# A change to a kernel

A Trainium2 kernel in Tile for eight cores. Each change is traced through the code before it is run; then its result is given, and at the end why.

## The inputs

From the reference program:

~~~python
kernel_name = 'mk_adaln_d1_jaxref_r8_79fd5a'
_drawn_inputs = setup_float32
def setup_float32(seed: int=0):
    np.random.seed(seed)
    _w = jnp.asarray
    def _L0_attn_setup():
        import jax, jax.numpy as jnp
        import numpy as np
        B, S, E = (2, 256, 128)
        H, W_SIZE = (16, 128)
        D = E // H
        key = jax.random.key(0)
        ks = jax.random.split(key, 7)
        std = 1.0 / np.sqrt(E)
        return {'x': jax.random.normal(ks[0], (B, S, E), dtype=jnp.float32), 'Wq': jax.random.normal(ks[1], (E, E), dtype=jnp.float32) * std, 'bq': jax.random.normal(ks[2], (E,), dtype=jnp.float32) * std, 'Wk': jax.random.normal(ks[3], (E, E), dtype=jnp.float32) * std, 'bk': jax.random.normal(ks[4], (E,), dtype=jnp.float32) * std, 'Wv': jax.random.normal(ks[5], (E, E), dtype=jnp.float32) * std, 'bv': jax.random.normal(ks[6], (E,), dtype=jnp.float32) * std}
    _L0_attn_in = _L0_attn_setup()
    def _L0_ffn_setup():
        import jax, jax.numpy as jnp
        import numpy as np
        D_MODEL = 128
        N_EXPERTS = 8
        TOP_K = 2
        FFN_HIDDEN = 4 * D_MODEL
        key = jax.random.key(0)
        ks = jax.random.split(key, 6)
        def xavier(k, shape):
            fan_in, fan_out = (shape[-2], shape[-1])
            lim = jnp.sqrt(6.0 / (fan_in + fan_out))
            return jax.random.uniform(k, shape, jnp.float32, -lim, lim)
        x = jax.random.normal(ks[0], (4, 256, D_MODEL), jnp.float32)
        w_gate = xavier(ks[1], (N_EXPERTS, D_MODEL))
        W1 = xavier(ks[2], (N_EXPERTS, D_MODEL, FFN_HIDDEN))
        b1 = jnp.zeros((N_EXPERTS, FFN_HIDDEN), jnp.float32)
        W2 = xavier(ks[3], (N_EXPERTS, FFN_HIDDEN, D_MODEL))
        b2 = jnp.zeros((N_EXPERTS, D_MODEL), jnp.float32)
        return {'x': x, 'w_gate': w_gate, 'W1': W1, 'b1': b1, 'W2': W2, 'b2': b2}
    _L0_ffn_in = _L0_ffn_setup()
    _L0_c = _w((lambda *s: np.random.randn(*s).astype(np.float32) * 0.05)(32, 128))
    _L0_wmod = _w((lambda *s: np.random.randn(*s).astype(np.float32) * 0.05)(128, 6 * 128) * 128 ** (-0.5))
    _d = {'L0_attn_x': _L0_attn_in['x'], 'L0_attn_Wq': _L0_attn_in['Wq'], 'L0_attn_bq': _L0_attn_in['bq'], 'L0_attn_Wk': _L0_attn_in['Wk'], 'L0_attn_bk': _L0_attn_in['bk'], 'L0_attn_Wv': _L0_attn_in['Wv'], 'L0_attn_bv': _L0_attn_in['bv'], 'L0_ffn_w_gate': _L0_ffn_in['w_gate'], 'L0_ffn_W1': _L0_ffn_in['W1'], 'L0_ffn_b1': _L0_ffn_in['b1'], 'L0_ffn_W2': _L0_ffn_in['W2'], 'L0_ffn_b2': _L0_ffn_in['b2'], 'L0_c': _L0_c, 'L0_wmod': _L0_wmod}
    _x0 = _d['L0_attn_x']
    _d['L0_attn_x'] = jax.random.normal(jax.random.fold_in(jax.random.key(0), 1), (32, 256, 128), dtype=_x0.dtype)
    del _x0
    return _d
def setup_float32(seed=0):
    import zlib
    import numpy as np
    out = dict(_drawn_inputs(seed))
    spreads = {'L0_ffn_b1': (0.0, 0.764), 'L0_ffn_b2': (0.0, 0.611)}
    factors = {'L0_attn_bq': 8.0, 'L0_attn_bk': 8.0, 'L0_attn_bv': 8.0}
    for name, (base, spread) in spreads.items():
        noise = np.random.default_rng([zlib.crc32(name.encode()), seed]).standard_normal(out[name].shape)
        drawn = base * np.exp(spread * noise) if base else spread * noise
        out[name] = jnp.asarray(drawn.astype(out[name].dtype))
    for name, factor in factors.items():
        out[name] = (out[name] * factor).astype(out[name].dtype)
    return out
def setup_inputs():
    return {k: jnp.asarray(v).astype(jnp.bfloat16) for k, v in setup_float32(0).items()}
~~~

## The kernel

This version passes the check below.

~~~python
import concourse.bass as bass
from concourse import mybir
from concourse.bass import MemoryType
F32 = mybir.dt.float32
BF16 = mybir.dt.bfloat16
I32 = mybir.dt.int32
ALU = mybir.AluOpType
ACTF = mybir.ActivationFunctionType
ENG = mybir.EngineType
AXX = mybir.AxisListType.X
NB = 4
S = 256
E = 128
H = 16
D = 8
NX = 8
HC = 4
SCALE = float(D) ** -0.5
LIMIT = 128
def input_shard_spec():
    shard = ("core_a", "core_b", "hbm")
    return {"L0_attn_x": (shard, None, None), "L0_c": (shard, None)}
def kernel(tc, ins, outs):
    nc = tc.nc
    x, out = ins["L0_attn_x"], outs[0]
    with (
        tc.sbuf_pool(name="const", bufs=1) as cp,
        tc.sbuf_pool(name="work", bufs=2) as wp,
        tc.sbuf_pool(name="probs", bufs=12) as pp,
        tc.sbuf_pool(name="gel", bufs=10) as gp,
        tc.tile_pool(name="dr", bufs=1, space=MemoryType.DRAM) as dp,
        tc.psum_pool(name="ps_s", bufs=3) as ps_s,
        tc.psum_pool(name="ps_o", bufs=1) as ps_o,
        tc.psum_pool(name="ps_t", bufs=1) as ps_t,
    ):
        xn = cp.tile([128, 2, NB, E], BF16, name="xn")
        xr = cp.tile([128, NB, 2, E], BF16, name="xr")
        c_sb = cp.tile([NB, E], BF16, name="c_sb")
        wq_sb = cp.tile([128, 3, E], BF16, name="wq_sb")
        wmod_sb = cp.tile([128, 6, E], BF16, name="wmod_sb")
        w1_sb = cp.tile([128, NX, 512], BF16, name="w1_sb")
        w2_sb = cp.tile([128, NX * HC, E], BF16, name="w2_sb")
        b1_sb = cp.tile([NX * HC, 128], BF16, name="b1_sb")
        b2_sb = cp.tile([NX, E], BF16, name="b2_sb")
        wg_sb = cp.tile([NX, E], BF16, name="wg_sb")
        bq16 = cp.tile([16, D], BF16, name="bq16")
        bk4 = cp.tile([4, 32], BF16, name="bk4")
        bv1 = cp.tile([1, E], BF16, name="bv1")
        xv = x.rearrange("b (i p) e -> i p b e", p=128)
        nc.sync.dma_start(out=xn[:, 0], in_=xv[0])
        nc.scalar.dma_start(out=c_sb[:], in_=ins["L0_c"][:, :])
        nc.scalar.dma_start(out=wmod_sb[:], in_=ins["L0_wmod"].rearrange("k (n e) -> k n e", n=6))
        for i, n, t in ((1, "k", bk4), (0, "q", bq16), (2, "v", bv1)):
            nc.sync.dma_start(out=t[:], in_=ins["L0_attn_b" + n].rearrange("(g d) -> g d", d=t.shape[1]))
            nc.sync.dma_start(out=wq_sb[:, i, :], in_=ins["L0_attn_W" + n][:, :])
        nc.sync.dma_start(out=xn[:, 1], in_=xv[1])
        nc.sync.dma_start(out=xr[:], in_=x.rearrange("b (p r) e -> p b r e", r=2))
        nc.sync.dma_start(out=wg_sb[:], in_=ins["L0_ffn_w_gate"][:, :])
        nc.sync.dma_start(out=b1_sb[:], in_=ins["L0_ffn_b1"].rearrange("e (h p) -> (e h) p", p=128))
        nc.sync.dma_start(out=b2_sb[:], in_=ins["L0_ffn_b2"][:, :])
        ident = cp.tile([128, 128], BF16, name="ident")
        nc.gpsimd.memset(ident[:], 0.0)
        nc.gpsimd.affine_select(out=ident[:], in_=ident[:], pattern=[[-1, 128]], compare_op=ALU.not_equal, fill=1.0, base=0, channel_multiplier=1)
        warm = cp.tile([128, 512], BF16, name="warm")
        nc.vector.memset(warm[:], 0.0)
        scr = cp.tile([128, 1], F32, name="scr")
        nc.scalar.activation(scr[:], warm[:, 0:1], ACTF.Exp)
        wqr = cp.tile([128, 16, 4, D], BF16, name="wqr")
        wkv = cp.tile([128, 2, E], BF16, name="wkv")
        e16 = cp.tile([16, 16, 64], BF16, name="e16")
        nc.vector.memset(e16[:], 0.0)
        nc.gpsimd.affine_select(out=e16[:], in_=e16[:], pattern=[[-1, 16], [0, 64]], compare_op=ALU.not_equal, fill=1.0, base=0, channel_multiplier=1)
        half8 = cp.tile([128, 8], F32, name="half8")
        nc.vector.memset(half8[:], -0.5)
        ones1 = cp.tile([128, 1], BF16, name="ones1")
        nc.vector.memset(ones1[:], 1.0)
        qT = cp.tile([128, S, H], BF16, name="qT")
        kT = cp.tile([128, S, H], BF16, name="kT")
        v_sb = [cp.tile([128, NB, 8, 2, 32], BF16, name="v_sb%d" % i) for i in range(2)]
        for t in v_sb:
            nc.vector.memset(t[:], 0.0)
            nc.vector.memset(t[:, :, :, :, 8:9], 1.0)
        ones_r = cp.tile([1, 128], BF16, name="ones_r")
        nc.vector.memset(ones_r[:], 1.0)
        mask4 = cp.tile([128, 4], F32, name="mask4")
        nc.vector.tensor_reduce(mask4[:], ident[:].rearrange("p (c g d) -> p g c d", c=4, d=D), mybir.AxisListType.XY, ALU.add)
        m01 = cp.tile([128, 2, S], F32, name="m01")
        ms = tc.manual_schedule(engines={ENG.PE, ENG.Activation, ENG.DVE, ENG.Pool})
        ms.__enter__()
        in_s = [True]
        def tps(dtype=F32, shape=(128, 512), name="t"):
            if in_s[0]:
                return ps_s.tile(list(shape), dtype, name=name, tag="s")
            return ps_t.tile(list(shape), dtype, name=name, tag="t")
        def dummy(n, ap):
            for _ in range(n):
                nc.tensor.matmul(ap, warm[:, 0:128], warm[:], start=True, stop=True)
        warm_ps = ps_o.tile([128, 512], F32, name="warm_ps", tag="o")
        dummy(5, warm_ps[:])
        pc = tps(BF16, (128, 8), name="p_c")
        nc.tensor.transpose(pc[:, 0:NB], c_sb[:], ident[0:NB, 0:NB])
        th_ = cp.tile([128, NB], F32, name="th_")
        nc.scalar.activation(th_[:], pc[:, 0:NB], ACTF.Tanh, scale=0.5)
        silu2 = cp.tile([128, NB], BF16, name="silu2")
        def stats2(srcs, tag):
            n = len(srcs)
            st = wp.tile([128, n, 6], F32, name="st", tag="st" + tag)
            mv = wp.tile([128, n, 2], F32, name="mv", tag="mv" + tag)
            rs = wp.tile([128, n], F32, name="rs", tag="rs" + tag)
            for i, s in enumerate(srcs):
                nc.vector.bn_stats(st[:, i, :], s)
            for i in range(n):
                nc.vector.bn_aggr(mv[:, i, :], st[:, i, :])
            nc.vector.tensor_scalar(rs[:], mv[:, :, 1], 1e-5, None, ALU.add)
            return mv, rs
        def rsqrt(rs):
            n = rs.shape[1]
            nc.gpsimd.tensor_tensor(rs[:], rs[:], half8[:, 0:n], ALU.pow)
        def weight_T(i):
            p = tps(BF16, (128, 128), name="p_w")
            nc.tensor.transpose(p[:], wq_sb[:, i, :], ident[:])
            return p
        dummy(3, warm_ps[:])
        pk = weight_T(1)
        nc.scalar.copy(wkv[:, 0], pk[:])
        pq = weight_T(0)
        nc.scalar.copy(wqr[:], pq[:].rearrange("p (g d) -> p g d", d=D)[:, :, None, :].to_broadcast([128, 16, 4, D]))
        ln0 = []
        for k in range(2):
            ln0.append(stats2([xn[:, 0, b, :] for b in (2 * k, 2 * k + 1)], "a%d" % k))
            rsqrt(ln0[k][1])
            if k == 0:
                nc.vector.scalar_tensor_tensor(silu2[:], th_[:], 1.0, pc[:, 0:NB], ALU.add, ALU.mult)
        pm = tps(F32, (128, 6, NB), name="pm")
        for n in range(6):
            nc.tensor.matmul(pm[:, n, :], wmod_sb[:, n, :], silu2[:], start=True, stop=True)
        dummy(2, warm_ps[:])
        mod = cp.tile([128, 6, NB], F32, name="mod")
        bsp = cp.tile([128, 16], F32, name="bsp")
        bkd = cp.tile([128, 4], F32, name="bkd")
        bqp = cp.tile([16, 16, D], BF16, name="bqp")
        bkp = cp.tile([4, 4, 32], BF16, name="bkp")
        def bias_pad():
            nc.vector.tensor_copy(bqp[:], bq16[:][:, None, :].to_broadcast([16, 16, D]))
            nc.vector.tensor_copy(bkp[:], bk4[:][:, None, :].to_broadcast([4, 4, 32]))
        def bias_setup():
            pbs = tps(F32, (128, 32), name="p_bs")
            nc.tensor.matmul(pbs[:, 0:4], bkp[:].rearrange("g c d -> g (c d)"), ident[0:4, 0:4], start=True, stop=True)
            nc.tensor.matmul(pbs[:, 16:32], bqp[:].rearrange("g c d -> g (c d)"), ident[0:16, 0:16], start=True, stop=True)
            nc.vector.tensor_copy(bkd[:], pbs[:, 0:4])
            nc.vector.tensor_copy(bsp[:], pbs[:, 16:32])
        def late_consts():
            nc.gpsimd.memset(m01[:], 1.0)
            nc.gpsimd.affine_select(out=m01[:], in_=m01[:], pattern=[[-1, 2], [1, S]], compare_op=ALU.is_ge, fill=0.0, base=128, channel_multiplier=-2)
            nc.gpsimd.affine_select(out=m01[:], in_=m01[:], pattern=[[1, 2], [-1, S]], compare_op=ALU.is_gt, fill=0.0, base=128, channel_multiplier=2)
        hT = cp.tile([128, NB, S], BF16, name="hT")
        def ln1_z(th, k, mv, rs):
            z = wp.tile([128, 2, E], BF16, name="z1", tag="z1%d" % k)
            for i in range(2):
                nc.vector.tensor_scalar(z[:, i, :], xn[:, th, 2 * k + i, :], mv[:, i, 0:1], rs[:, i : i + 1], ALU.subtract, ALU.mult)
            return z
        def ln1_T(z):
            p = tps(BF16, (128, 2, 128), name="p_z")
            for i in range(2):
                nc.tensor.transpose(p[:, i, :], z[:, i, :], ident[:])
            return p
        def ln1_evac(th, k, p, act):
            for i in range(2):
                b = 2 * k + i
                dst = hT[:, b, th * 128 : th * 128 + 128]
                if act:
                    nc.scalar.activation(dst, p[:, i, :], ACTF.Identity, scale=mod[:, 1, b : b + 1], bias=mod[:, 0, b : b + 1])
                else:
                    nc.vector.tensor_scalar(dst, p[:, i, :], mod[:, 1, b : b + 1], mod[:, 0, b : b + 1], ALU.mult, ALU.add)
        z0 = ln1_z(0, 0, *ln0[0])
        nc.vector.tensor_scalar(mod[:], pm[:], 0.5, None, ALU.mult)
        nc.vector.tensor_scalar(mod[:, 1::3, :], mod[:, 1::3, :], 1.0, None, ALU.add)
        bias_pad()
        z1 = ln1_z(0, 1, *ln0[1])
        in_s[0] = False
        warm_alt = ps_s.tile([128, 512], F32, name="warm_alt", tag="s")
        pq0 = [ps_t.tile([128, 8, 64], F32, name="p_q0", tag="t"), ps_o.tile([128, 8, 64], F32, name="p_q1", tag="o")]
        in_s[0] = True
        def rows(ch, q):
            if ch < 2:
                return hT[:, q, ch * 64 : ch * 64 + 64]
            return hT[:, 2 * (ch - 2) + q % 2, 128 + (q // 2) * 64 : 192 + (q // 2) * 64]
        def bias_mm(p, gh):
            for c in range(4):
                nc.tensor.matmul(p[32 * c : 32 * c + 32].rearrange("p g t -> p (g t)"), bqp[:, 0:4].rearrange("g c d -> g (c d)"), e16[:, gh * 8 : gh * 8 + 8, :].rearrange("p g t -> p (g t)"), start=True, stop=False)
        def q_mm(p, ch, gh, first):
            for gi in range(8):
                for q in range(4):
                    nc.tensor.matmul(p[32 * q : 32 * q + 32, gi, :], wqr[:, gh * 8 + gi].rearrange("p a d -> p (a d)"), rows(ch, q), start=first, stop=first or gi == 7)
        def q_out(p, ch, gh, act):
            dst = qT[:, ch * 64 : ch * 64 + 64, gh * 8 : gh * 8 + 8].rearrange("p t g -> p g t")
            if act:
                nc.scalar.copy(dst, p)
            else:
                nc.vector.tensor_tensor(dst, p, bsp[:, gh * 8 : gh * 8 + 8][:, :, None].to_broadcast([128, 8, 64]), ALU.add)
        def q_chunk(ch, gh):
            p = tps(F32, (128, 8, 64), name="p_q")
            q_mm(p, ch, gh, True)
            q_out(p[:], ch, gh, False)
        def k_chunk(ch):
            p = tps(F32, (128, 4, 64), name="p_k")
            for G in range(4):
                for q in range(4):
                    nc.tensor.matmul(p[32 * q : 32 * q + 32, G, :], wkv[:, 0, G * 32 : G * 32 + 32], rows(ch, q), start=True, stop=True)
            for G in range(4):
                nc.vector.scalar_tensor_tensor(
                    kT[:, ch * 64 : ch * 64 + 64, G * 4 : G * 4 + 4], p[:, G, :, None].to_broadcast([128, 64, 4]), bkd[:, G : G + 1],
                    mask4[:][:, None, :].to_broadcast([128, 64, 4]), ALU.add, ALU.mult)
        v_dr = [dp.tile([NB, 128, E], BF16, name="v_dr%d" % i) for i in range(2)]
        v_nat = [cp.tile([128, NB, E], BF16, name="v_nat%d" % i) for i in range(2)]
        def v_proj(th, act):
            p = tps(F32, (128, NB, E), name="p_v")
            nc.tensor.matmul(p[:], ones_r[:], bv1[:][:, None, :].to_broadcast([1, NB, E]), start=True, stop=False)
            for c in range(NB):
                nc.tensor.matmul(p[:, c, :], hT[:, c, th * 128 : th * 128 + 128], wkv[:, 1], start=False, stop=c == NB - 1)
            if act:
                nc.scalar.copy(v_nat[th][:], p[:])
            else:
                nc.vector.tensor_copy(v_nat[th][:], p[:])
            nc.sync.dma_start(out=v_dr[th][:].rearrange("c t e -> t c e"), in_=v_nat[th][:])
            nc.sync.dma_start(out=v_sb[th][:].rearrange("p c k j x -> p (c k j) x")[:, :, 0:D], in_=v_dr[th][:].rearrange("c (k t) (g d) -> (t g) (c k) d", t=8, d=D))
        at = cp.tile([128, NB, 2, E], F32, name="at")
        recs = cp.tile([128, 8, 16], F32, name="recs")
        x1 = cp.tile([128, NB, 2, E], F32, name="x1")
        h2T = cp.tile([128, NB, S], BF16, name="h2T")
        cw = cp.tile([128, NB, 2, NX], F32, name="cw")
        gates = cp.tile([128, 2, NB, E], F32, name="gates")
        qv = qT[:].rearrange("p t g -> p (t g)")
        kv = kT[:].rearrange("p t g -> p (t g)")
        one_reg = nc.gpsimd.to_reg(1.0)
        NS = 16
        st_ps, st_P, st_post = {}, {}, []
        def emit_qk(s):
            for u in (2 * s, 2 * s + 1):
                st_ps[u] = ps_s.tile([128, 2, 2, S], F32, name="s_ps", tag="s")
            for jb in range(2):
                for q in range(4):
                    nc.tensor.matmul(
                        st_ps[2 * s + q // 2][:, q % 2, jb, :],
                        kv[32 * q : 32 * q + 32, s * 256 + jb * 128 : s * 256 + jb * 128 + 128],
                        qv[32 * q : 32 * q + 32, s * 256 : s * 256 + 256],
                        start=True, stop=True,
                    )
        def emit_exp(u):
            P = pp.tile([128, 2, 2, S], BF16, name="P")
            st_P[u] = P
            nc.scalar.activation(P[:], st_ps.pop(u)[:], ACTF.Exp, scale=SCALE)
            nc.gpsimd.affine_select(out=P[:, :, 0, 128:256], in_=P[:, :, 0, 128:256], pattern=[[0, 2], [-1, 128]], compare_op=ALU.is_ge, fill=one_reg, base=0, channel_multiplier=1)
            nc.gpsimd.affine_select(out=P[:, :, 1, 0:128], in_=P[:, :, 1, 0:128], pattern=[[0, 2], [1, 128]], compare_op=ALU.is_gt, fill=one_reg, base=0, channel_multiplier=-1)
        def v_of(s, q, jb):
            if s < 8:
                return v_sb[0][:, q, s, jb, :]
            pr, k = (s - 8) // 4, s % 4
            return v_sb[1][:, 2 * pr + q % 2, 4 * (q // 2) + k, jb, :]
        oo_of, oT_of = {}, {}
        def emit_pv(s):
            if s % 2 == 0:
                oo_of[s // 2] = ps_o.tile([128, 512], F32, name="o_ps", tag="o")
            o = oo_of[s // 2]
            for jb in range(2):
                for q in range(4):
                    nc.tensor.matmul(o[32 * q : 32 * q + 32, 0:256], v_of(s, q, jb), st_P[2 * s + q // 2][:, q % 2, jb, :], start=(jb == 0), stop=(jb == 1))
            for u in (2 * s, 2 * s + 1):
                st_P.pop(u)
            oT = wp.tile([128, 256], BF16, name="oT")
            nc.vector.tensor_copy(oT[:], o[:, 0:256])
            oT_of[s] = oT
        sel9 = ident[:].rearrange("p (q x) -> p q x", q=4)[:, :, 0:9]
        def emit_t(s):
            oT, g = oT_of.pop(s), s // 2
            o = oo_of[g][:, 256:400].rearrange("p (t q r d) -> p t q r d", t=2, q=4, r=2)
            for r in range(2):
                nc.tensor.matmul(o[:, s % 2, :, r, :], oT[:, r::2], sel9, start=True, stop=True)
            if s % 2 == 0:
                return
            rec = recs[:, g].rearrange("p (t q r) -> p t q r", t=2, q=4)
            nc.vector.reciprocal(rec, o[:, :, :, :, 8])
            for t in range(2):
                h0 = s - 1 + t
                if s < 8:
                    dst = at[:, :, :, h0 * D : h0 * D + D].rearrange("p c r d -> p (c r) d")
                    src, rc, sh = o[:, t].rearrange("p q r d -> p (q r) d"), rec[:, t].rearrange("p q r -> p (q r)"), [128, 8, D]
                    nc.vector.tensor_tensor(dst, src[:, :, 0:8], rc[:, :, None].to_broadcast(sh), ALU.mult)
                else:
                    pr, k = (h0 - 8) // 4, h0 % 4
                    dst = at[:, 2 * pr : 2 * pr + 2, :, 64:128].rearrange("p c r (hh k d) -> p hh (c r) k d", hh=2, d=D)[:, :, :, k, :]
                    src, rc = o[:, t].rearrange("p (hh c) r d -> p hh (c r) d", hh=2), rec[:, t].rearrange("p (hh c) r -> p hh (c r)", hh=2)
                    nc.vector.tensor_tensor(dst, src[:, :, :, 0:8], rc[:, :, :, None].to_broadcast([128, 2, 4, D]), ALU.mult)
            if s % 4 == 3:
                if s < 8:
                    residual(slice(0, 4), slice((s // 4) * 32, (s // 4) * 32 + 32))
                else:
                    pr = (s - 8) // 4
                    residual(slice(2 * pr, 2 * pr + 2), slice(64, 128))
        def residual(bs, cols):
            n, nb = cols.stop - cols.start, bs.stop - bs.start
            nc.vector.tensor_tensor(x1[:, bs, :, cols], at[:, bs, :, cols], gates[:, 0, bs, cols][:, :, None, :].to_broadcast([128, nb, 2, n]), ALU.mult)
            nc.vector.tensor_tensor(x1[:, bs, :, cols], x1[:, bs, :, cols], xr[:, bs, :, cols], ALU.add)
        def guard(dst):
            rv = recs[:].rearrange("p g x -> p (g x)")
            g1 = wp.tile([128, 128], F32, name="g1_")
            nc.vector.tensor_scalar(g1[:], rv, 1e-30, None, ALU.is_ge)
            g2 = wp.tile([128, 128], F32, name="g2_")
            nc.vector.scalar_tensor_tensor(g2[:], rv, 1e20, g1[:], ALU.is_le, ALU.mult)
            nc.vector.tensor_reduce(dst, g2[:], AXX, ALU.min)
        def safe_attention():
            for s0, n in ((0, 8), (8, 4), (12, 4)):
                with tc.For_i(0, n, 1) as k:
                    qs = wp.tile([128, S], BF16, name="qs")
                    nc.vector.tensor_copy(qs[:], qv[:, bass.ds(k * 256 + s0 * 256, 256)])
                    ks = wp.tile([128, S], BF16, name="ks")
                    nc.vector.tensor_copy(ks[:], kv[:, bass.ds(k * 256 + s0 * 256, 256)])
                    for q in range(4):
                        if s0 == 0:
                            c, vv, h8 = q, v_sb[0][:, q : q + 1, bass.ds(k, 1)], k * 8
                        else:
                            c, hh = (s0 - 8) // 2 + q % 2, q // 2
                            vv, h8 = v_sb[1][:, c : c + 1, bass.ds(k + 4 * hh, 1)], k * 8 + (64 + 32 * hh)
                        vs = wp.tile([128, 1, 1, 2, 32], BF16, name="vs")
                        nc.vector.tensor_copy(vs[:], vv)
                        s = tps(F32, (128, 2, S), name="f_s")
                        for r in range(2):
                            nc.tensor.matmul(s[:, r, :], qs[32 * q : 32 * q + 32, r::2], ks[32 * q : 32 * q + 32, :], start=True, stop=True)
                        sm = wp.tile([128, 2, S], F32, name="f_sm")
                        nc.vector.tensor_tensor(sm[:], s[:], m01[:], ALU.mult)
                        nm = wp.tile([128, 2], F32, name="f_nm")
                        nc.vector.reduce_max(nm[:], sm[:], axis=AXX)
                        nc.vector.tensor_scalar(nm[:], nm[:], -SCALE, None, ALU.mult)
                        Pf = wp.tile([128, 2, S], BF16, name="f_P")
                        for r in range(2):
                            nc.scalar.activation(Pf[:, r, :], sm[:, r, :], ACTF.Exp, bias=nm[:, r : r + 1], scale=SCALE)
                        pt = tps(BF16, (128, 2, 2, 128), name="f_pt")
                        for r in range(2):
                            for jb in range(2):
                                nc.tensor.transpose(pt[:, r, jb, :], Pf[:, r, jb * 128 : jb * 128 + 128], ident[:])
                        PT = wp.tile([128, 2, 2, 128], BF16, name="f_PT")
                        nc.vector.tensor_copy(PT[:], pt[:])
                        po = tps(F32, (128, 2, 16), name="f_o")
                        for r in range(2):
                            for jb in range(2):
                                nc.tensor.matmul(po[:, r, 0:9], PT[:, r, jb, :], vs[:, 0, 0, jb, 0:9], start=(jb == 0), stop=(jb == 1))
                        fr = wp.tile([128, 2, 1], F32, name="f_r")
                        nc.vector.reciprocal(fr[:], po[:, :, 8:9])
                        nc.vector.tensor_tensor(at[:, c, :, bass.ds(h8, 8)], po[:, :, 0:8], fr[:].to_broadcast([128, 2, D]), ALU.mult)
        def post(pr):
            cs = (2 * pr, 2 * pr + 1)
            tiles = [(c, r) for c in cs for r in range(2)]
            mv, rs = stats2([x1[:, c, r, :] for c, r in tiles], "b")
            yield
            rsqrt(rs)
            yield
            z = wp.tile([128, 4, E], BF16, name="z2", tag="z2")
            for i, (c, r) in enumerate(tiles):
                nc.vector.tensor_scalar(z[:, i, :], x1[:, c, r, :], mv[:, i, 0:1], rs[:, i : i + 1], ALU.subtract, ALU.mult)
            yield
            p = tps(BF16, (128, 4, 128), name="p_z2")
            for i in range(4):
                nc.tensor.transpose(p[:, i, :], z[:, i, :], ident[:])
            for i, c in enumerate(cs):
                nc.vector.tensor_scalar(h2T[:, c, :], p[:, 2 * i : 2 * i + 2].rearrange("p a b -> p (a b)"), mod[:, 4, c : c + 1], mod[:, 3, c : c + 1], ALU.mult, ALU.add)
            yield
            pl = tps(F32, (128, 4, NX), name="p_l")
            for i, (c, r) in enumerate(tiles):
                nc.tensor.matmul(pl[:, i, :], h2T[:, c, r * 128 : (r + 1) * 128], wgT[:], start=True, stop=True)
            lg = wp.tile([128, 4, NX], F32, name="lg")
            nc.vector.tensor_copy(lg[:], pl[:])
            m8 = wp.tile([128, 4, 8], F32, name="m8")
            for i in range(4):
                nc.vector.max(m8[:, i, :], lg[:, i, :])
            sh4 = [128, 4, NX]
            df = wp.tile(sh4, F32, name="df")
            nc.vector.tensor_tensor(df[:], lg[:], m8[:, :, 0:1].to_broadcast(sh4), ALU.subtract)
            sel = wp.tile(sh4, F32, name="sel")
            nc.vector.tensor_tensor(sel[:], lg[:], m8[:, :, 1:2].to_broadcast(sh4), ALU.is_ge)
            yield
            tt = wp.tile(sh4, F32, name="tt")
            nc.scalar.activation(tt[:], df[:], ACTF.Tanh, scale=0.5)
            yield
            den = wp.tile(sh4, F32, name="den")
            nc.vector.tensor_scalar(den[:], tt[:], -1.0, 1.0, ALU.mult, ALU.add)
            nc.vector.reciprocal(den[:], den[:])
            ex = wp.tile(sh4, F32, name="ex")
            nc.vector.scalar_tensor_tensor(ex[:], tt[:], 1.0, den[:], ALU.add, ALU.mult)
            sm = wp.tile([128, 4, 1], F32, name="sm")
            nc.vector.reduce_sum(sm[:], ex[:], axis=AXX)
            nc.vector.reciprocal(sm[:], sm[:])
            nc.vector.tensor_tensor(ex[:], ex[:], sel[:], ALU.mult)
            nc.vector.tensor_tensor(cw[:, cs[0] : cs[1] + 1].rearrange("p a r e -> p (a r) e"), ex[:], sm[:].to_broadcast(sh4), ALU.mult)
            yield
        smal = cp.tile([128, 64], F32, name="smal")
        wgT = cp.tile([128, NX], BF16, name="wgT")
        b1T = smal[:, 0:32]
        def small_T():
            p = tps(BF16, (128, 64), name="p_sm")
            nc.tensor.transpose(p[:, 0:32], b1_sb[:], ident[0:32, 0:32])
            nc.tensor.transpose(p[:, 32:40], wg_sb[:], ident[0:NX, 0:NX])
            nc.vector.tensor_copy(smal[:, 0:40], p[:, 0:40])
            nc.vector.tensor_copy(wgT[:], smal[:, 32:40])
        def gate_rows():
            g2 = mod[:, 2::3, :]
            sg = cp.tile([128, 2, NB], F32, name="g_sg")
            nc.vector.tensor_scalar(sg[:], g2, 0.0, 0.5, ALU.is_ge, ALU.subtract)
            ab = cp.tile([128, 2, NB], F32, name="g_ab")
            nc.vector.tensor_tensor(ab[:], g2, sg[:], ALU.mult)
            gc = cp.tile([128, 2, NB], F32, name="g_c")
            nc.vector.tensor_scalar(ab[:], ab[:], 4.0, 0.5, ALU.mult, ALU.max)
            nc.vector.tensor_tensor(gc[:], ab[:], sg[:], ALU.mult)
            hi = cp.tile([128, 2, NB], BF16, name="g_hi")
            nc.vector.tensor_copy(hi[:], gc[:])
            lo = cp.tile([128, 2, NB], BF16, name="g_lo")
            nc.vector.tensor_tensor(lo[:], gc[:], hi[:], ALU.subtract)
            yield
            for i in range(2):
                for hb in range(2):
                    p = tps(F32, (128, 2, 128), name="p_gt")
                    for b in range(2):
                        for k, part in enumerate((hi, lo)):
                            nc.tensor.matmul(p[:, b, :], part[:, i, 2 * hb + b : 2 * hb + b + 1].to_broadcast([128, 128]), ident[:], start=(k == 0), stop=(k == 1))
                    nc.vector.tensor_copy(gates[:, i, 2 * hb : 2 * hb + 2], p[:])
                    yield
        def ln_th1():
            stats = [stats2([xn[:, 1, b, :] for b in (2 * k, 2 * k + 1)], "a%d" % k) for k in range(2)]
            yield
            for _, rs in stats:
                rsqrt(rs)
            yield
            zs = [ln1_z(1, k, *stats[k]) for k in range(2)]
            yield
            ln1_evac(1, 0, ln1_T(zs[0]), False)
            yield
            ln1_evac(1, 1, ln1_T(zs[1]), False)
            yield
        l1, gr = ln_th1(), gate_rows()
        def nx(g):
            return lambda: next(g)
        def big_weights():
            nc.sync.dma_start(out=w1_sb[:], in_=ins["L0_ffn_W1"].rearrange("e d h -> d e h"))
            nc.sync.dma_start(out=w2_sb[:], in_=ins["L0_ffn_W2"].rearrange("e (h p) d -> p (e h) d", p=128))
        bg = {
            0: [lambda: k_chunk(1), nx(l1)],
            1: [nx(l1), lambda: q_chunk(1, 0), nx(l1)],
            2: [lambda: q_chunk(1, 1)],
            3: [nx(l1), nx(l1), lambda: v_proj(1, False), big_weights],
            4: [lambda: k_chunk(2), nx(gr)],
            5: [lambda: q_chunk(2, 0)],
            6: [lambda: q_chunk(2, 1), nx(gr), nx(gr)],
            7: [small_T],
            8: [lambda: k_chunk(3)],
            9: [lambda: q_chunk(3, 0)],
            10: [lambda: q_chunk(3, 1)],
            11: [nx(gr), nx(gr)],
        }
        pv_at = {3: [0], 4: [1], 5: [2], 6: [3], 7: [4, 5], 8: [6], 9: [7], 10: [8], 11: [9], 12: [10, 11], 13: [12], 14: [13], 15: [14]}
        NC0 = 4 * E + 2
        obs = [cp.tile([128, NC0 if hf == 0 else 4 * E], BF16, name="ob%d" % hf) for hf in range(2)]
        everys = [cp.tile([128, 8, NC0 if hf == 0 else 4 * E], BF16, name="every%d" % hf) for hf in range(2)]
        nc.gpsimd.memset(obs[0][:, 4 * E : NC0], 1.0)
        accs, pys, gs_of, phs = {}, {}, {}, {}
        def ffn_bias(half):
            cwb = wp.tile([128, 4, NX], BF16, name="cwb")
            nc.vector.tensor_copy(cwb[:], cw[:, 2 * half : 2 * half + 2].rearrange("p a r e -> p (a r) e"))
            pcw = tps(BF16, (128, 512), name="p_cw")
            for t in range(4):
                nc.tensor.transpose(pcw[0:NX, t * 128 : (t + 1) * 128], cwb[:, t, :], ident[:])
            cwT = wp.tile([NX, 512], BF16, name="cwT")
            nc.vector.tensor_copy(cwT[:], pcw[0:NX, :])
            yield
            pb = tps(F32, (128, 4, E), name="p_b")
            for t in range(4):
                nc.tensor.matmul(pb[:, t, :], cwT[:, t * 128 : (t + 1) * 128], b2_sb[:], start=True, stop=True)
            nc.vector.tensor_tensor(accs[half][:], accs[half][:], pb[:], ALU.add)
            yield
        def g1(half, e, hp):
            rhs = h2T[:, 2 * half : 2 * half + 2, :].rearrange("p a b -> p (a b)")
            ph = ps_s.tile([128, 2, 512], F32, name="p_h", tag="s")
            phs[(half, e, hp)] = ph
            for k in range(2):
                hc = hp * 2 + k
                nc.tensor.matmul(ph[:, k, :], w1_sb[:, e, hc * 128 : (hc + 1) * 128], rhs, start=True, stop=True)
        def gelu(half, e, hp):
            ph = phs.pop((half, e, hp))
            for k in range(2):
                hc = hp * 2 + k
                g = gp.tile([128, 512], BF16, name="g")
                nc.scalar.activation(g[:], ph[:, k, :], ACTF.Gelu, bias=b1T[:, e * HC + hc : e * HC + hc + 1])
                gs_of.setdefault((half, e), []).append(g)
        def g2(half, e, part):
            pool, tag = ((ps_o, "o"), (ps_t, "t"))[part]
            py, gs = pool.tile([128, 2, E], F32, name="p_y", tag=tag), gs_of[(half, e)]
            if e == 0 and part == 0:
                accs[half] = wp.tile([128, 4, E], F32, name="acc")
            acc = accs[half]
            for t in (2 * part, 2 * part + 1):
                for hc in range(HC):
                    nc.tensor.matmul(py[:, t % 2, :], gs[hc][:, t * 128 : (t + 1) * 128], w2_sb[:, e * HC + hc, :], start=(hc == 0), stop=(hc == HC - 1))
            for t in (2 * part, 2 * part + 1):
                wcol = cw[:, 2 * half + t // 2, t % 2, e : e + 1]
                if e == 0:
                    nc.vector.tensor_scalar(acc[:, t, :], py[:, t % 2, :], wcol, None, ALU.mult)
                else:
                    nc.vector.scalar_tensor_tensor(acc[:, t, :], py[:, t % 2, :], wcol, acc[:, t, :], ALU.mult, ALU.add)
        def finish_half(half):
            acc = accs[half]
            for bi in range(2):
                av = acc[:, 2 * bi : 2 * bi + 2, :]
                nc.vector.tensor_tensor(av, av, gates[:, 1, half * 2 + bi, :][:, None, :].to_broadcast([128, 2, E]), ALU.mult)
                nc.vector.tensor_tensor(obs[half][:, bi * 256 : bi * 256 + 256].rearrange("p (r e) -> p r e", r=2), av, x1[:, half * 2 + bi], ALU.add)
        ov = out.rearrange("(k h b) (p r) e -> h p k b r e", k=8, h=2, r=2)
        def gather(half):
            ev, iv = everys[half][:], obs[half][:]
            with tc.collective(replica_groups=[list(range(8))], shared_outs=[ev], sems=1) as cc:
                (recv,) = cc.sems
                cc.remote_dma_broadcast_einops(ev, iv, remote_sem=recv, repeat="R p f -> S p R f")
                cc.wait_inc(recv, 16, acquire=[ev])
            for b in range(2):
                nc.sync.dma_start(out=ov[half][:, :, b].rearrange("p k r e -> p k (r e)"), in_=everys[half][:, :, b * 256 : b * 256 + 256])
        for gh in range(2):
            bias_mm(pq0[gh], gh)
        pz = ln1_T(z0)
        dummy(1, warm_alt[:])
        ln1_evac(0, 0, pz, True)
        pz = ln1_T(z1)
        dummy(2, warm_alt[:])
        ln1_evac(0, 1, pz, False)
        bias_setup()
        pvw = weight_T(2)
        nc.scalar.copy(wkv[:, 1], pvw[:])
        k_chunk(0)
        for gh in range(2):
            q_mm(pq0[gh], 0, gh, False)
            q_out(pq0[gh][:], 0, gh, True)
        v_proj(0, True)
        late_consts()
        in_s[0] = False
        emit_qk(0)
        tq = []
        for s in range(NS):
            emit_exp(2 * s)
            emit_exp(2 * s + 1)
            if s + 1 < NS:
                emit_qk(s + 1)
            for v in pv_at.get(s, ()):
                if tq:
                    emit_t(tq.pop())
                emit_pv(v)
                tq.append(v)
            for f in bg.get(s, ()):
                f()
            if s >= 14:
                if not st_post:
                    st_post.append(post(0))
                for _ in range(2):
                    next(st_post[0], None)
        for v in (15,):
            emit_t(tq.pop())
            emit_pv(v)
            tq.append(v)
        emit_t(tq.pop())
        in_s[0] = True
        guard(obs[0][:, 4 * E : 4 * E + 1])
        b0, b1, post1 = ffn_bias(0), ffn_bias(1), post(1)
        halfsteps = [(half, e, hp) for half in range(2) for e in range(NX) for hp in range(2)]
        g1(*halfsteps[0])
        pend = []
        for k, (half, e, hp) in enumerate(halfsteps):
            gelu(half, e, hp)
            if k + 1 < len(halfsteps):
                g1(*halfsteps[k + 1])
            if k < 3:
                next(st_post[0], None)
            if k >= 2:
                ph, pe, _ = halfsteps[k - 2]
                g2(ph, pe, hp)
                if pe == NX - 1 and hp == 1:
                    finish_half(ph)
                    gather(ph)
            if 3 <= k:
                next(b0, None)
            if 3 <= k:
                next(post1, None)
            if 20 <= k:
                next(b1, None)
            if k == 30:
                ok8 = wp.tile([128, 1], BF16, name="ok8")
                nc.vector.tensor_reduce(ok8[:], everys[0][:, :, 4 * E], AXX, ALU.min)
                pg = tps(F32, (128, 8), name="p_g")
                nc.tensor.matmul(pg[0:1, 0:1], ok8[:], ones1[:], start=True, stop=True)
                fl = wp.tile([1, 1], I32, name="fl")
                nc.vector.tensor_copy(fl[:], pg[0:1, 0:1])
        g2(1, NX - 1, 0)
        g2(1, NX - 1, 1)
        finish_half(1)
        ms.__exit__(None, None, None)
        gather(1)
        good = nc.values_load(fl[:], min_val=0, max_val=128)
        with tc.If(good < LIMIT):
            safe_attention()
            for pr in range(2):
                residual(slice(2 * pr, 2 * pr + 2), slice(0, E))
                for _ in post(pr):
                    pass
            for half in range(2):
                for e in range(NX):
                    gs_of.pop((half, e), None)
                    for hp in range(2):
                        g1(half, e, hp)
                        gelu(half, e, hp)
                    for part in range(2):
                        g2(half, e, part)
                for _ in ffn_bias(half):
                    pass
                finish_half(half)
                gather(half)
~~~

## The check

Each version is built for the chip and then run in the instruction-level simulator with its race detector on. The run must end, and the outputs must be finite and agree with the reference within bounds. A version can fail by a data race, a semaphore race, a deadlock, NaN or inf, wrong values, a read of memory that it has not written, or a refusal by the build. The simulator fills memory that was never written with NaN and refuses most reads of bytes that still belong to an earlier tile. Tile gives a tile its slot at its first write; tiles of one tag take their slots in the order in which the code first writes them, while other ready work may be reordered; a deadlock over slots is found when the kernel is built. The race detector takes semaphore waits and drains, with what follows from them, as order. Queue order serves between TensorE's matmuls and transposes, except in the row-tile case below; on another engine it does not order a compute instruction's write after an earlier compute instruction's read, whatever the distance. It also counts as data races, when nothing orders them, two engines on one PSUM bank and 32-partition quadrant, reads included; two matmuls from different row tiles of one tiling mode into one bank and quadrant; and two Pool instructions in which different Q7 cores both read or both write the same 16 partitions, the cores being counted from each operand's start partition. A wait on an engine's compute instruction covers its earlier compute instructions. Most reads of SBUF or PSUM bytes last written under another tensor's name are refused, padding included.

## Change 1, to the kernel above

~~~diff
--- before.py
+++ after.py
@@ -26,7 +26,7 @@
     with (
         tc.sbuf_pool(name="const", bufs=1) as cp,
         tc.sbuf_pool(name="work", bufs=2) as wp,
-        tc.sbuf_pool(name="probs", bufs=12) as pp,
+        tc.sbuf_pool(name="probs", bufs=16) as pp,
         tc.sbuf_pool(name="gel", bufs=10) as gp,
         tc.tile_pool(name="dr", bufs=1, space=MemoryType.DRAM) as dp,
         tc.psum_pool(name="ps_s", bufs=3) as ps_s,
@@ -76,16 +76,16 @@
         nc.vector.memset(ones1[:], 1.0)
         qT = cp.tile([128, S, H], BF16, name="qT")
         kT = cp.tile([128, S, H], BF16, name="kT")
-        v_sb = [cp.tile([128, NB, 8, 2, 32], BF16, name="v_sb%d" % i) for i in range(2)]
+        v_sb = [cp.tile([128, 32, 32], BF16, name="v_sb%d" % i) for i in range(4)]
         for t in v_sb:
             nc.vector.memset(t[:], 0.0)
-            nc.vector.memset(t[:, :, :, :, 8:9], 1.0)
+            nc.vector.memset(t[:, :, 8:9], 1.0)
         ones_r = cp.tile([1, 128], BF16, name="ones_r")
         nc.vector.memset(ones_r[:], 1.0)
         mask4 = cp.tile([128, 4], F32, name="mask4")
         nc.vector.tensor_reduce(mask4[:], ident[:].rearrange("p (c g d) -> p g c d", c=4, d=D), mybir.AxisListType.XY, ALU.add)
         m01 = cp.tile([128, 2, S], F32, name="m01")
-        ms = tc.manual_schedule(engines={ENG.PE, ENG.Activation, ENG.DVE, ENG.Pool})
+        ms = tc.manual_schedule(engines={ENG.PE, ENG.Activation, ENG.DVE, ENG.Pool, ENG.SP})
         ms.__enter__()
         in_s = [True]
         def tps(dtype=F32, shape=(128, 512), name="t"):
@@ -202,7 +202,7 @@
             p = tps(F32, (128, 8, 64), name="p_q")
             q_mm(p, ch, gh, True)
             q_out(p[:], ch, gh, False)
-        def k_chunk(ch):
+        def k_chunk(ch, between=None):
             p = tps(F32, (128, 4, 64), name="p_k")
             for G in range(4):
                 for q in range(4):
@@ -211,7 +211,9 @@
                 nc.vector.scalar_tensor_tensor(
                     kT[:, ch * 64 : ch * 64 + 64, G * 4 : G * 4 + 4], p[:, G, :, None].to_broadcast([128, 64, 4]), bkd[:, G : G + 1],
                     mask4[:][:, None, :].to_broadcast([128, 64, 4]), ALU.add, ALU.mult)
-        v_dr = [dp.tile([NB, 128, E], BF16, name="v_dr%d" % i) for i in range(2)]
+                if between is not None:
+                    next(between, None)
+        v_dr = [dp.tile([64 * NB, E], BF16, name="v_dr%d" % i) for i in range(4)]
         v_nat = [cp.tile([128, NB, E], BF16, name="v_nat%d" % i) for i in range(2)]
         def v_proj(th, act):
             p = tps(F32, (128, NB, E), name="p_v")
@@ -222,8 +224,12 @@
                 nc.scalar.copy(v_nat[th][:], p[:])
             else:
                 nc.vector.tensor_copy(v_nat[th][:], p[:])
-            nc.sync.dma_start(out=v_dr[th][:].rearrange("c t e -> t c e"), in_=v_nat[th][:])
-            nc.sync.dma_start(out=v_sb[th][:].rearrange("p c k j x -> p (c k j) x")[:, :, 0:D], in_=v_dr[th][:].rearrange("c (k t) (g d) -> (t g) (c k) d", t=8, d=D))
+            for i in range(2):
+                ch = 2 * th + i
+                src = v_nat[th][64 * i : 64 * i + 64] if th == 0 else v_nat[th][:, 2 * i : 2 * i + 2]
+                nc.sync.dma_start(out=v_dr[ch][:].rearrange("(c t) e -> t c e", c=src.shape[1]), in_=src)
+            for ch in (2 * th, 2 * th + 1):
+                nc.sync.dma_start(out=v_sb[ch][:, :, 0:D], in_=v_dr[ch][:].rearrange("(k t) (g d) -> (t g) k d", t=8, d=D))
         at = cp.tile([128, NB, 2, E], F32, name="at")
         recs = cp.tile([128, 8, 16], F32, name="recs")
         x1 = cp.tile([128, NB, 2, E], F32, name="x1")
@@ -253,10 +259,7 @@
             nc.gpsimd.affine_select(out=P[:, :, 0, 128:256], in_=P[:, :, 0, 128:256], pattern=[[0, 2], [-1, 128]], compare_op=ALU.is_ge, fill=one_reg, base=0, channel_multiplier=1)
             nc.gpsimd.affine_select(out=P[:, :, 1, 0:128], in_=P[:, :, 1, 0:128], pattern=[[0, 2], [1, 128]], compare_op=ALU.is_gt, fill=one_reg, base=0, channel_multiplier=-1)
         def v_of(s, q, jb):
-            if s < 8:
-                return v_sb[0][:, q, s, jb, :]
-            pr, k = (s - 8) // 4, s % 4
-            return v_sb[1][:, 2 * pr + q % 2, 4 * (q // 2) + k, jb, :]
+            return v_sb[s // 4][:, (q * 4 if s < 8 else (q % 2) * 8 + (q // 2) * 4) * 2 + (s % 4) * 2 + jb, :]
         oo_of, oT_of = {}, {}
         def emit_pv(s):
             if s % 2 == 0:
@@ -267,7 +270,7 @@
                     nc.tensor.matmul(o[32 * q : 32 * q + 32, 0:256], v_of(s, q, jb), st_P[2 * s + q // 2][:, q % 2, jb, :], start=(jb == 0), stop=(jb == 1))
             for u in (2 * s, 2 * s + 1):
                 st_P.pop(u)
-            oT = wp.tile([128, 256], BF16, name="oT")
+            oT = wp.tile([128, 256], BF16, name="oT", bufs=3)
             nc.vector.tensor_copy(oT[:], o[:, 0:256])
             oT_of[s] = oT
         sel9 = ident[:].rearrange("p (q x) -> p q x", q=4)[:, :, 0:9]
@@ -276,6 +279,8 @@
             o = oo_of[g][:, 256:400].rearrange("p (t q r d) -> p t q r d", t=2, q=4, r=2)
             for r in range(2):
                 nc.tensor.matmul(o[:, s % 2, :, r, :], oT[:, r::2], sel9, start=True, stop=True)
+            for _ in range(4):
+                nc.tensor.matmul(oo_of[g][:, 400:512], warm[:, 0:128], warm[:, 0:112], start=True, stop=True)
             if s % 2 == 0:
                 return
             rec = recs[:, g].rearrange("p (t q r) -> p t q r", t=2, q=4)
@@ -309,20 +314,20 @@
             nc.vector.scalar_tensor_tensor(g2[:], rv, 1e20, g1[:], ALU.is_le, ALU.mult)
             nc.vector.tensor_reduce(dst, g2[:], AXX, ALU.min)
         def safe_attention():
-            for s0, n in ((0, 8), (8, 4), (12, 4)):
-                with tc.For_i(0, n, 1) as k:
+            for s0 in (0, 4, 8, 12):
+                with tc.For_i(0, 4, 1) as k:
                     qs = wp.tile([128, S], BF16, name="qs")
                     nc.vector.tensor_copy(qs[:], qv[:, bass.ds(k * 256 + s0 * 256, 256)])
                     ks = wp.tile([128, S], BF16, name="ks")
                     nc.vector.tensor_copy(ks[:], kv[:, bass.ds(k * 256 + s0 * 256, 256)])
                     for q in range(4):
-                        if s0 == 0:
-                            c, vv, h8 = q, v_sb[0][:, q : q + 1, bass.ds(k, 1)], k * 8
+                        if s0 < 8:
+                            c, base, h8 = q, q * 8, k * 8 + s0 * 8
                         else:
                             c, hh = (s0 - 8) // 2 + q % 2, q // 2
-                            vv, h8 = v_sb[1][:, c : c + 1, bass.ds(k + 4 * hh, 1)], k * 8 + (64 + 32 * hh)
-                        vs = wp.tile([128, 1, 1, 2, 32], BF16, name="vs")
-                        nc.vector.tensor_copy(vs[:], vv)
+                            base, h8 = (q % 2) * 16 + hh * 8, k * 8 + (64 + 32 * hh)
+                        vs = wp.tile([128, 2, 32], BF16, name="vs")
+                        nc.vector.tensor_copy(vs[:], v_sb[s0 // 4][:, bass.ds(k * 2 + base, 2), :])
                         s = tps(F32, (128, 2, S), name="f_s")
                         for r in range(2):
                             nc.tensor.matmul(s[:, r, :], qs[32 * q : 32 * q + 32, r::2], ks[32 * q : 32 * q + 32, :], start=True, stop=True)
@@ -343,7 +348,7 @@
                         po = tps(F32, (128, 2, 16), name="f_o")
                         for r in range(2):
                             for jb in range(2):
-                                nc.tensor.matmul(po[:, r, 0:9], PT[:, r, jb, :], vs[:, 0, 0, jb, 0:9], start=(jb == 0), stop=(jb == 1))
+                                nc.tensor.matmul(po[:, r, 0:9], PT[:, r, jb, :], vs[:, jb, 0:9], start=(jb == 0), stop=(jb == 1))
                         fr = wp.tile([128, 2, 1], F32, name="f_r")
                         nc.vector.reciprocal(fr[:], po[:, :, 8:9])
                         nc.vector.tensor_tensor(at[:, c, :, bass.ds(h8, 8)], po[:, :, 0:8], fr[:].to_broadcast([128, 2, D]), ALU.mult)
@@ -405,13 +410,18 @@
             g2 = mod[:, 2::3, :]
             sg = cp.tile([128, 2, NB], F32, name="g_sg")
             nc.vector.tensor_scalar(sg[:], g2, 0.0, 0.5, ALU.is_ge, ALU.subtract)
+            yield
             ab = cp.tile([128, 2, NB], F32, name="g_ab")
             nc.vector.tensor_tensor(ab[:], g2, sg[:], ALU.mult)
+            yield
             gc = cp.tile([128, 2, NB], F32, name="g_c")
             nc.vector.tensor_scalar(ab[:], ab[:], 4.0, 0.5, ALU.mult, ALU.max)
+            yield
             nc.vector.tensor_tensor(gc[:], ab[:], sg[:], ALU.mult)
+            yield
             hi = cp.tile([128, 2, NB], BF16, name="g_hi")
             nc.vector.tensor_copy(hi[:], gc[:])
+            yield
             lo = cp.tile([128, 2, NB], BF16, name="g_lo")
             nc.vector.tensor_tensor(lo[:], gc[:], hi[:], ALU.subtract)
             yield
@@ -443,19 +453,19 @@
             nc.sync.dma_start(out=w2_sb[:], in_=ins["L0_ffn_W2"].rearrange("e (h p) d -> p (e h) d", p=128))
         bg = {
             0: [lambda: k_chunk(1), nx(l1)],
-            1: [nx(l1), lambda: q_chunk(1, 0), nx(l1)],
-            2: [lambda: q_chunk(1, 1)],
-            3: [nx(l1), nx(l1), lambda: v_proj(1, False), big_weights],
-            4: [lambda: k_chunk(2), nx(gr)],
-            5: [lambda: q_chunk(2, 0)],
-            6: [lambda: q_chunk(2, 1), nx(gr), nx(gr)],
-            7: [small_T],
+            1: [nx(l1), lambda: q_chunk(1, 0)],
+            2: [nx(l1), lambda: q_chunk(1, 1), nx(l1)],
+            3: [nx(l1)],
+            4: [lambda: v_proj(1, False), lambda: k_chunk(2, gr), big_weights],
+            5: [lambda: q_chunk(2, 0), nx(gr), nx(gr)],
+            6: [lambda: q_chunk(2, 1), nx(gr)],
+            7: [nx(gr), small_T],
             8: [lambda: k_chunk(3)],
             9: [lambda: q_chunk(3, 0)],
             10: [lambda: q_chunk(3, 1)],
             11: [nx(gr), nx(gr)],
         }
-        pv_at = {3: [0], 4: [1], 5: [2], 6: [3], 7: [4, 5], 8: [6], 9: [7], 10: [8], 11: [9], 12: [10, 11], 13: [12], 14: [13], 15: [14]}
+        pv_at = {4: [0], 5: [1], 6: [2], 7: [3], 8: [4, 5], 9: [6], 10: [7], 11: [8, 9], 12: [10, 11], 13: [12], 14: [13], 15: [14]}
         NC0 = 4 * E + 2
         obs = [cp.tile([128, NC0 if hf == 0 else 4 * E], BF16, name="ob%d" % hf) for hf in range(2)]
         everys = [cp.tile([128, 8, NC0 if hf == 0 else 4 * E], BF16, name="every%d" % hf) for hf in range(2)]
@@ -535,18 +545,23 @@
             q_mm(pq0[gh], 0, gh, False)
             q_out(pq0[gh][:], 0, gh, True)
         v_proj(0, True)
-        late_consts()
         in_s[0] = False
         emit_qk(0)
         tq = []
         for s in range(NS):
             emit_exp(2 * s)
             emit_exp(2 * s + 1)
+            pvs = pv_at.get(s, ())
+            for v in pvs[:1]:
+                if tq:
+                    emit_t(tq.pop())
+                emit_pv(v)
+                tq.append(v)
             if s + 1 < NS:
                 emit_qk(s + 1)
-            for v in pv_at.get(s, ()):
-                if tq:
-                    emit_t(tq.pop())
+            if tq:
+                emit_t(tq.pop())
+            for v in pvs[1:]:
                 emit_pv(v)
                 tq.append(v)
             for f in bg.get(s, ()):
@@ -556,11 +571,10 @@
                     st_post.append(post(0))
                 for _ in range(2):
                     next(st_post[0], None)
-        for v in (15,):
+        if tq:
             emit_t(tq.pop())
-            emit_pv(v)
-            tq.append(v)
-        emit_t(tq.pop())
+        emit_pv(15)
+        emit_t(15)
         in_s[0] = True
         guard(obs[0][:, 4 * E : 4 * E + 1])
         b0, b1, post1 = ffn_bias(0), ffn_bias(1), post(1)
@@ -585,6 +599,8 @@
                 next(post1, None)
             if 20 <= k:
                 next(b1, None)
+            if k == 4:
+                late_consts()
             if k == 30:
                 ok8 = wp.tile([128, 1], BF16, name="ok8")
                 nc.vector.tensor_reduce(ok8[:], everys[0][:, :, 4 * E], AXX, ALU.min)
~~~

### Trace

1. The diff, hunk by hunk.
- `probs` goes from 12 to 16 buffers (2,048 B each per partition).
- `v_sb` goes from two `[128, NB, 8, 2, 32]` tiles to four `[128, 32, 32]` tiles; both memsets are reshaped.
- `ENG.SP` joins the manual schedule.
- `k_chunk` gains `between` and calls `next(between, None)` once per `G`.
- `v_dr` becomes four DRAM tiles `[256, E]`; `v_proj` issues two stores and two loads per `th`.
- `v_of` uses a flat index into `v_sb[s // 4]`.
- `oT` gets `bufs=3`.
- `emit_t` adds four matmuls into `oo_of[g][:, 400:512]`.
- `safe_attention` runs four loops of 4 and reads the new `v_sb`.
- `gate_rows` gains five yields.
- `bg` and `pv_at` are rescheduled.
- The main loop puts the first PV before `emit_qk(s + 1)` and `emit_t` after it; the tail is rewritten.
- `late_consts()` moves to `k == 4`.

2. Space. `probs` grows by 4 × 2,048 = 8,192 B. `v_sb` keeps 8,192 B in all. `oT` adds one 512 B slot. The large constants (w1, w2, qT, kT and v_sb at 8 KiB each, everys near 16 KiB, x1, at and gates at 4 KiB each, the rest small) come to roughly 95 KiB; probs is 32 KiB, gel 10 KiB, work a few tens. The Trainium skill's SBUF page gives about 208 KiB usable, so this is not near the limit. PSUM is unchanged: 3 × 2 + 1 + 1 = 8 banks.

3. V layout, `th = 0`. Does `v_of` find the old tokens? `src` is `v_nat[0][64*i : 64*i+64]`, shape [64, 4, 128], so row = c*64 + t and k = row//8 = 8c + t//8. For s = 5, q = 2, jb = 1 the tokens are 88 to 95, which in chunk 1 are 24 to 31, so k = 16 + 3 = 19. The code gives (2*4)*2 + 1*2 + 1 = 19. This agrees.

4. V layout, `th = 1`. `src` is [128, 2, E], row = c*128 + t, k = 16c + t//8. For s = 14, q = 3, jb = 0: `v_sb[3]`, index (8 + 4)*2 + 2*2 = 28; by layout c = 1 and token block 4 + 2 = 6, giving 16 + 12 = 28. `safe_attention` uses base (q % 2)*16 + hh*8 plus 2k, which is the same. Columns 0:8 come from the DMA, column 8 from the memset of ones, the rest from the memset of zeros, so all 32 are written.

5. SP in program order: can it block? The order is the V stores and loads of `th = 0`, those of `th = 1`, `big_weights`, then the outputs of `gather(0)`. Each waits only on work traced earlier. No cycle appears in the printed lines.

6. P slots and PSUM. At s = 4 ten P tiles exist before PV 0 frees two; at s = 8 the count is 18 − 8 = 10, then two PVs. It never reaches 16. The new filler matmuls write columns 400:512 of the `o` bank (112 fp32), while the selector outputs end at 400. Their `start=True` clears the bank's written bits, but each PV group has both matmuls of its quadrant issued inside `emit_pv`, so no group is open then. The DVE reads of that bank are dependencies within one tile and are serialised.

7. The tq order. s = 4: PV 0, `emit_qk(5)`, `emit_t(0)`. s = 5: PV 1, t(1). s = 6: PV 2, t(2). s = 7: PV 3, `emit_qk(8)`, t(3). s = 8: PV 4, t(4), PV 5. s = 9: t(5), PV 6, t(6). s = 15: PV 14, t(14). Tail: PV 15, t(15). Each `o` tile is finished before the next is first written.

8. `emit_t` is now in the same trip as its PV, and before `bg`. Who needs something from `bg`? `emit_t(3)` has s % 4 == 3 and s < 8, so it calls `residual(slice(0, 4), slice(0, 32))`, which reads `gates[:, 0, bs, cols]` for all four batches. Is `gates[:, 0]` written by then?

9. Counting yields of `gate_rows`: sg is 1, ab 2, the clamp 3, gc 4, hi 5, lo 6. Then 7 writes `gates[:, 0, 0:2]`, 8 writes `gates[:, 0, 2:4]`, and 9 and 10 write `gates[:, 1]`.
Calls of next: `k_chunk(2, gr)` at s = 4 makes 1 to 4 (one per `G`). s = 5 has two `nx(gr)`: 5 and 6. s = 6 has one: 7. s = 7 has `nx(gr)` in `[nx(gr), small_T]`: 8.

10. At s = 7 the loop reaches `if tq: emit_t(tq.pop())` before `for f in bg.get(s, ())`. So `residual` is traced, and executed on DVE in code order under the manual schedule, before call 8. `gates[:, 0, 2:4]` has no writer traced ahead of this read. Tile orders the later write after the read, so it makes no race; it fixes the wrong order in place.
In the kernel before the change, s = 6 made calls 2 and 3, which were both halves of `gates[:, 0]`, and t(3) came at s = 7, so the order held there.

11. What does the read return? `gates` is its own `const` tile with one buffer, and its slot was taken at call 7. The half for batches 2 and 3 was never written, so it holds the simulator's NaN fill. `x1[:, 2:4, :, 0:32]` = at × NaN is NaN, and adding `xr` keeps it NaN. t(7) at s = 10 writes only columns 32:64, and s ≥ 8 only 64:128, so nothing repairs it. `post(1)` then takes `bn_stats` over these rows, and the output of batches 2 and 3 follows. `guard` looks only at `recs`, so the flag does not select the fallback because of this.

12. Remaining places. hT for `th = 1` is complete at s = 3 (the fifth `l1` call) before `v_proj(1)` and `k_chunk(2)` at s = 4. `emit_qk(8)` at s = 7 follows `q_chunk(2, 1)` at s = 6. `emit_qk(12)` at s = 11 follows s = 10. `m01` is written at k == 4, before its only reader in the `If`. These close.

13. Weighing. The early read of `gates[:, 0, 2:4]` is certain on every schedule; nothing before it stops the build on the printed lines. The fill is NaN and no earlier tile owned those bytes, so the forecast is that NaN appears in x1 at `residual` and travels on. The root is a read of unwritten bytes, so a report in those terms is the nearest alternative.

Verdict before the run: it produces NaN or inf (chance of passing: 4 in 100).

### Result

The version read memory that it had not written, or went out of bounds.

~~~text
concourse.bass_interp.WorkerFailure: Worker process crashed during simulation: 1 (exit code 1), 2 (exit code 1), 3 (exit code 1), 4 (exit code 1), 5 (exit code 1), 6 (exit code 1), 7 (exit code 1), 8 (exit code 1)
Worker 1 raised RuntimeError: Attempt to read data for sbuf tensor gates_263 (id: 59) accessed memory that's partially uninitialized
(The other workers' errors are in this exception's `raised`, and on stderr.)
~~~

## Trying a fix

Steps 9 to 11 found it: `gates_263`, refused on every worker, is the tile whose `gates[:, 0, 2:4]` is written by call 8 of `gate_rows`, after `emit_t(3)` at s = 7. The repair must put call 8 into trip 6, where the old kernel finished both halves.

~~~diff
--- before.py
+++ after.py
@@ -459,6 +459,6 @@
             4: [lambda: v_proj(1, False), lambda: k_chunk(2, gr), big_weights],
             5: [lambda: q_chunk(2, 0), nx(gr), nx(gr)],
-            6: [lambda: q_chunk(2, 1), nx(gr)],
-            7: [nx(gr), small_T],
+            6: [lambda: q_chunk(2, 1), nx(gr), nx(gr)],
+            7: [small_T],
             8: [lambda: k_chunk(3)],
             9: [lambda: q_chunk(3, 0)],
~~~

Calls 7 and 8 now both fall in s = 6, so all of `gates[:, 0]` is written before `residual` at s = 7. The total stays ten, and s = 11 still makes calls 9 and 10 for `gates[:, 1]`. The two `p_gt` tiles follow one another in the one `t` slot, each copied out at once. What remains is a fault further on that the refusal hid, such as SP's program order around `gather(0)`; nothing printed shows one. Chance of passing: 88 in 100.

The patched version passed the check.

The pass confirms that moving call 8 closes the fault and that nothing it hid fails this check; the patched version was not run on a chip. It is a cure that gives up only the change's spreading of the two `gates[:, 0]` halves over s = 6 and s = 7. "must put call 8 into trip 6" is too strict: s = 5 would do, if call 7 is moved there too. "refused on every worker" overreads: only worker 1's refusal is printed.

## Why change 1 failed

The deciding rule is code order, from how Tile tracks accesses: a read traced before its writer cannot wait for it. The simulator then refuses a read of bytes never written.

By the code, a chip would multiply by whatever those SBUF bytes held and carry it into the outputs of batches 2 and 3 (not run).

The trace in hindsight. The cause was reached, but the form of the failure was not: the run stopped at the read itself. Steps 8 to 10 decided it, and their count of calls 7 and 8 against the `residual` read at s = 7 holds. Step 8 is too wide in "in the same trip as its PV": by the new loop and `pv_at` the PVs 5, 9 and 11 get their `emit_t` one trip later; PV 3, which decides, does not. Step 11 is false in that "it holds the simulator's NaN fill" was taken as a value returned to the multiply; the read was refused. Step 13 is false in "NaN appears in x1 at `residual` and travels on": `x1` got no value from that read. Its named alternative, "a read of unwritten bytes", is what the message says. Step 5 rested on its words "No cycle appears in the printed lines"; the patched version's pass settles that doubt for the simulator.

To carry over. When yields are added to a generator that is advanced from a schedule table, recount which `next` call performs each write, and compare it with the first read in the loop, including whether reads run before the table's entries within one trip.
